# A change to a kernel

A Trainium2 kernel in raw Bass. Each change is traced through the code before it is run; then its result is given, and at the end why.

## The inputs

From the reference program:

~~~python
kernel_name = 'mk_macaron_d2_jaxref_r8_c91a48'
~~~

The reference program's inputs, by name, type and shape:

~~~text
L0_attn_x: float32 [2, 1024, 256]
L0_attn_w_qkv: float32 [6144, 256]
L0_attn_w_out: float32 [256, 2048]
L0_ffn_w_gate_up: float32 [2048, 256]
L0_ffn_w_proj: float32 [256, 1024]
L1_attn_W_Q: float32 [256, 256]
L1_attn_W_K: float32 [256, 256]
L1_attn_W_V: float32 [256, 256]
L1_ffn_gate_w: float32 [8, 256]
L1_ffn_gate_b: float32 [8]
L1_ffn_W1: float32 [8, 128, 256]
L1_ffn_W2: float32 [8, 256, 128]
L1_ffn_W3: float32 [8, 128, 256]
L1_ffn_Ws1: float32 [128, 256]
L1_ffn_Ws2: float32 [256, 128]
L1_ffn_Ws3: float32 [128, 256]
~~~

## The kernel

This version passes the check below. Parts that the changes do not touch are left out, as marked.

~~~python
import math
from collections import namedtuple
import numpy as np
import concourse.bass as bass
from concourse import mybir
from concourse.alu_op_type import AluOpType as ALU
B, S, D = 2, 1024, 256
P = 128
TT = S // P
DC = D // P
HALF = 512
NHALF = S // HALF
TPH = HALF // P
# ... lines 14 to 33 left out
    half = D // 2
# ... lines 35 to 49 left out
class Signal:
    def __init__(self, sem, stages, per_pair, per_head, first):
        self.sem, self.stages, self.per_pair, self.per_head, self.first = sem, stages, per_pair, per_head, first
    def at(self, b, n):
        done = 0
        for count, chunk in self.stages:
            if 0 < n <= count:
                return done + ((n - 1) // chunk * B + b) * chunk + (n - 1) % chunk + 1
            done, n = done + B * count, n - count
        raise ValueError(n)
    def before(self, b, stage):
        return sum(B * count for count, _ in self.stages[:stage]) + b * self.stages[stage][0]
# ... lines 62 to 65 left out
def build_program(nc, x, w_qkv, w_out, w_gu, w_proj, W_Q, W_K, W_V, gate_w, gate_b, W1, W2, W3, Ws1, Ws2, Ws3,
# ... lines 67 to 78 left out
        t = nc.alloc_sbuf_tensor_at(name, list(shape), dt, offset=place["at"])
# ... lines 80 to 151 left out
        for part, groups, at in (("gu", NG_GU, of_gu), ("p", NG_P, of_p)):
# ... lines 153 to 246 left out
    X_STAGES = [(TT, TT), (HEADS * TT, 2 * TT), (TT, TT), (NX * TT, NX * TT), (TT, TT), (NX * TT, NX * TT)]
    LN_X = [FFN_X[0], ATT_X, FFN_X[1], MOE_X[0], RET_X, MOE_X[1]]
    NLN = len(LN_X)
    def x_final(b, l, t):
        if l in (4, NLN):
            return x_added.before(0, l - 1) + TPH * down_no[NX - 1, NHALF * b + t // TPH] + t % TPH + 1
        return x_added.at(b, LN_X[l] - TT + t + 1)
# ... lines 254 to 264 left out
    SLOTS = 2 * TT
# ... lines 266 to 332 left out
    LN_SIDE = {"first": (1, 1), "last": (0, 2), "tail": (0, 2)}
# ... lines 334 to 347 left out
    with ctx:
# ... lines 349 to 352 left out
        bank = [two_banks[i // 2][:, (i % 2) * HALF:(i % 2 + 1) * HALF] for i in range(8)]
# ... lines 354 to 364 left out
        x_added = signal("x_added", X_STAGES, SLOTS, first=B * TT)
# ... lines 366 to 369 left out
        xT_psum, xT_hi_done, xT_done = (signal(n, NLN * NHALF * DC, stages=NLN) for n in ("xT_psum", "xT_hi_done", "xT_done"))
# ... lines 371 to 389 left out
        r_qhi, r_qlo = signal("r_qhi", 8), signal("r_qlo", 8)
# ... lines 391 to 412 left out
        o_hi_done, o_lo_done = signal("o_hi_done", 0, BLOCKS), signal("o_lo_done", 0, BLOCKS)
        op_psum = signal("op_psum", 0, 8)
        SETUP_GU = [(c, r0) for r0 in range(0, 2 * FT, 4) for c in range(DC)]
        SETUP_BANK = [2, 3, 4, 5]
        GU_BY_V = (5, 7)
        N_GU = len(SETUP_GU)
        N_WP = FT // 2
        N_GU_ACT, N_GU_V = N_GU - len(GU_BY_V), len(GU_BY_V)
        SQ_FIRST, SQ_AT = 2, [(1, 0), (1, 1), (1, 2), (1, 3), (1, 4), (2, 0), (2, 1), (2, 2), (2, 3), (2, 4)]
        N_SETUP_ACT, N_SETUP_V = 1 + N_GU_ACT + N_WP // 2, N_GU_V + N_WP // 2
        N_ROUTER = 20
        LN_GROUPS = NHALF * DC
        UPS = ([(0, 0), (1, 0), (0, 1), (1, 1), (2, 0), (2, 1), (0, 2), (1, 2), (2, 2), (0, 3), (1, 3), (2, 3)]
               + [(e, c) for e in (3, 4, 5) for c in range(QUARTERS)]
               + [(e, c) for h in range(B) for e in (6, 7, 8) for c in (2 * h, 2 * h + 1)])
        up_no = {u: i for i, u in enumerate(UPS)}
        NU = len(UPS)
        DOWNS = ([(0, 0), (1, 0), (0, 1), (1, 1), (2, 0), (2, 1), (0, 2), (0, 3), (1, 2), (1, 3), (2, 2), (2, 3)] + UPS[12:])
        down_no = {d: i for i, d in enumerate(DOWNS)}
        FIRST_DOWN, TWO_DOWNS = 6, (18, 22, 26, 28)
        downs_after, at_down = [], 0
        for i in range(NU):
            count = 0 if i < FIRST_DOWN else 2 if i in TWO_DOWNS else 1
            downs_after.append(range(at_down, at_down + count))
# ... lines 437 to 443 stand in the diff
        LN_AFTER = next(i for i in range(NU) if LAST_OF_FIRST in downs_after[i])
        assert LN_AFTER + 4 < NU
        assert sorted(DOWNS) == sorted(UPS)
        RET_QK = [(m, half) for half in range(NHALF) for m in range(2)]
        N_RET_SPLIT = 5
        MIX_BANK = [(4, 5, 6, 7, 4, 5, 6, 7), (4, 5, 6, 7, 4, 5, 2, 3)]
        SCORES_FIRST, SCORES_LN = 6, 8
        RET_STEPS = [(nh, mt, max(0, mt - nh * TPH) * P) for nh in range(NHALF) for mt in range((nh + 1) * TPH)]
        block = ctx.enter_context(nc.Block())
        w_qkv_v = w_qkv.rearrange("(m n r p) d -> m n p r d", m=3, r=2, p=P)
        w_out_v = w_out.rearrange("(c p) (n o) -> n p c o", p=P, o=2 * HD)
        @block.sync
        def _(sp):
            for i in range(2):
                sp.dma_start(of_part(raw, i).rearrange("p (r g) k -> p r (g k)", r=FT),
                             w_gu[i * FF:(i + 1) * FF].rearrange("(r p) d -> p r d", p=P)).then_inc(w_in[i].sem, 16)
            sp.dma_start(raw[1][:].rearrange("p (r g) k -> p r (g k)", r=DC),
                         w_proj.rearrange("(r p) h -> p r h", p=P)).then_inc(w_in[2].sem, 16)
            sp.dma_start(ident[:], t_ident).then_inc(consts_in.sem, 16)
            sp.dma_start(small[:], t_small).then_inc(consts_in.sem, 16)
            sp.dma_start(ones_all[:], t_ones).then_inc(consts_in.sem, 16)
            sp.dma_start(l_ones[:], t_ones[0:3]).then_inc(consts_in.sem, 16)
            sp.dma_start(X[:, 0], x[0].rearrange("(t p) d -> p t d", p=P)).then_inc(x_in[0].sem, 16)
            sp.dma_start(gw_raw[:], gate_w).then_inc(consts_in.sem, 16)
# ... lines 468 to 538 left out
            sp.wait_ge(x_added.sem, x_added.before(0, 3))
# ... lines 540 to 547 left out
            for b in range(B):
                dst = out.rearrange("b (h t p) d -> b h p t d", p=P, h=NHALF)[b:b + 1]
                for half in range(NHALF):
                    sp.wait_ge(x_added.sem, x_final(b, NLN, (half + 1) * TPH - 1))
# ... lines 552 to 555 left out
        def _(pool):
            def rsqrt_ln(b, l, half):
                pool.wait_ge(ln_var.sem, ln_var.at(b, NHALF * l + half + 1))
                tiles = slice(half * TPH, (half + 1) * TPH)
                nc.gpsimd.tensor_tensor(rstd[:, b, tiles], ve[:, b, tiles], neg_half[:, tiles], ALU.pow).then_inc(ln_rstd.sem, 1)
            rsqrt_ln(0, 0, 0)
            def ffn(f, l):
# ... lines 563 to 566 left out
                def sum_squares(s):
# ... lines 568 to 572 left out
                    elif phase >= 2:
# ... lines 574 to 580 left out
                rsqrt_ln(0, l, 1)
                for s in range(NS):
                    phase, ht = s // FT, s % FT
                    if phase and ht == SQUARES_AFTER:
                        if phase < 3:
                            rsqrt_ln(1, l, phase - 1)
                        else:
                            rsqrt_ln(0, l + 1, 1)
# ... lines 589 to 596 left out
                    if phase == 2 and ht == 4:
                        rsqrt_ln(0, l + 1, 0)
# ... lines 599 to 613 left out
            def attention_pair(body, base):
# ... lines 615 to 628 left out
                for s in range(SLOTS if has_slots(body) else 1):
# ... lines 630 to 636 left out
                    elif has_before(body):
# ... lines 638 to 643 left out
                    if body == "last" and s == 8:
                        rsqrt_ln(0, 2, 0)
            def attention():
# ... lines 647 to 653 left out
                for half in range(NHALF):
                    rsqrt_ln(1, 1, half)
                attention_pair("first", 0)
                attention_pair("second", 1)
                for p in range(2, NP - 1):
                    attention_pair("odd" if p % B else "even", p)
                attention_pair("last", NP - 1)
                attention_pair("tail", NP)
            def experts(m, l):
                rsqrt_ln(1, l, 0)
                rsqrt_ln(1, l, 1)
                for i, (e, c) in enumerate(UPS):
                    slot = (m * NX + e) % LAG
                    pool.wait_ge(mo_hi_done.sem, mo_hi_done.in_head(m, i + 1))
                    nc.gpsimd.tensor_tensor(mT_lo[:, slot, c, :], mo_h[:, i % 2, :], mT_hi[:, slot, c, :],
                                            ALU.subtract).then_inc(mo_lo_done.sem, 1)
                    if m == 0 and i == LN_AFTER:
                        rsqrt_ln(0, l + 1, 0)
                        rsqrt_ln(0, l + 1, 1)
            def rotation(b, groups):
                for g in groups:
                    m, half = RET_QK[g]
                    cols = slice(half * HALF, (half + 1) * HALF)
                    pool.wait_ge(r_cosine_even.sem, r_cosine_even.at(b, g + 1))
                    nc.gpsimd.tensor_tensor(rot[:, g % 2, 0, :], rot[:, g % 2, 0, :], rot[:, g % 2, 1, :], ALU.subtract).then_inc(r_even.sem, 1)
                    for n, (which, chunk) in enumerate(((2, 1), (0, 0))):
                        pool.wait_ge(r_qhi.sem, r_qhi.at(b, 2 * g + n + 1))
                        nc.gpsimd.tensor_tensor(rq_lo[:, m, chunk, cols], rot[:, g % 2, which, :], fl(rq_hi[:, m, chunk, cols]),
# ... lines 682 to 689 stand in the diff
                    nc.gpsimd.tensor_tensor(at_lo[:, mt, c0:], ra_[:, i % 4, c0:], fl(at_hi[:, mt, c0:]),
                                            ALU.subtract).then_inc(r_atlo.sem, 1)
                if b < B - 1:
                    rotation(b + 1, (0, 1))
            ffn(0, 0)
# ... lines 695 to 700 stand in the diff
            experts(1, 5)
        @block.scalar
        def _(act):
            copy = ACT.Copy
            def doubled_abs(i):
                act.wait_ge(w_in[i].sem, 16)
                nc.scalar.activation(of_part(q_abs2, i), of_part(raw, i), ACT.Abs, scale=2.0).then_inc(w_abs[i].sem, 1)
            def bf16_of(i):
                nc.scalar.activation(of_part(q_w, i), of_part(raw, i), copy).then_inc(w_bf16[i].sem, 1)
            def scaled(i):
                act.wait_ge(quant_step[i].sem, 2)
                to, scale = of_part(q_scaled, i), of_part(q_scale, i)
                nc.scalar.activation(to, scale.unsqueeze(2).broadcast_to([P, scale.shape[1], GROUP]), copy).then_inc(w_scaled[i].sem, 1)
            doubled_abs(0)
            doubled_abs(1)
            scaled(0)
            bf16_of(0)
            bf16_of(1)
            act.wait_ge(consts_in.sem, 96)
            nc.scalar.activation(identb[:], ident[:], copy).then_inc(identb_made.sem, 1)
            scaled(1)
            def ln_hi_part(b, l, half, c, src):
                act.wait_ge(xT_psum.sem, xT_psum.at(b, l * LN_GROUPS + half * DC + c + 1))
                nc.scalar.activation(x16[:, b, c, half, 0, :], src, copy).then_inc(xT_hi_done.sem, 1)
            def ln_hi(b, l, half):
                for c in range(DC):
                    ln_hi_part(b, l, half, c, bank[6 + c])
# ... lines 728 to 734 left out
            for i, (c, r0) in enumerate(SETUP_GU):
                if i in GU_BY_V:
                    continue
                if i == N_GU // 2:
                    doubled_abs(2)
                    bf16_of(2)
                    ln_hi(0, 0, 0)
# ... lines 742 to 751 left out
            def ffn(f, l):
# ... lines 753 to 760 left out
                def square(s):
# ... lines 762 to 764 left out
                    elif ht and phase:
# ... lines 766 to 768 left out
                for s in range(NS):
# ... lines 770 to 773 left out
                    if (f, s) == (0, 4):
                        ln_hi(0, l, 1)
# ... lines 776 to 781 left out
                    if f and s == 5:
                        ln_hi(0, l, 1)
                    if f == 0 and (phase, ht) in SQ_AT:
                        weights_squared(SQ_FIRST + SQ_AT.index((phase, ht)))
                    if phase in (1, 2) and ht == 6:
                        ln_hi(1, l, phase - 1)
                    if phase == 3 and ht in (3, 7):
                        ln_hi(0, l + 1, ht // 4)
# ... lines 790 to 814 left out
            def attention_pair(body, base):
# ... lines 816 to 819 left out
                def exponentials(z):
# ... lines 821 to 824 left out
                    elif has_before(body):
# ... lines 826 to 828 left out
                def probs_hi(z):
# ... lines 830 to 832 left out
                    elif has_before(body):
                        act.wait_ge(pt_in[z % 4].sem, of(pt_in[z % 4], 32 * BLOCKS, -1))
                    nc.scalar.activation(Ph[:, z % 4, :], Pm[:, (base * SLOTS + z) % 3, :], copy).then_inc(ph_done.sem, 1)
                def out_hi(w, d):
# ... lines 837 to 839 left out
                    elif has_before(body):
# ... lines 841 to 850 left out
                def side_work(side):
# ... lines 852 to 855 left out
                    elif side.name == "w":
                        weights_hi(side.i, src, of_head(w_psum, W_ORDER.index(side.i) + 1, side.d))
                    elif side.name == "v":
                        values_hi((base + side.d) % 2, side.i, src, of(v_psum, side.i + 1, side.d))
                    elif side.name == "ln":
                        of_x, l = LN_SIDE[body]
                        ln_hi_part(of_x, l, side.i // DC, side.i % DC, src)
                    elif side.name == "wo":
# ... lines 864 to 918 left out
            def experts(m, l):
# ... lines 920 to 938 left out
                for i in range(NU):
# ... lines 940 to 942 left out
                    if i == 2:
                        ln_hi(1, l, 0)
                    if i in (2, 10):
                        router_exponential(i // 10)
                    if i == 5:
                        ln_hi(1, l, 1)
                    if m == 0 and i == NU - 2:
                        ln_hi(0, l + 1, 0)
                    if i in WEIGHTS_AFTER:
                        expert_weights_hi(q0 + WEIGHTS_AFTER[i])
                    if m == 0 and i in (14, 19, 22):
                        retention_weights_hi((14, 19, 22).index(i))
                if m == 0:
                    ln_hi(0, l + 1, 1)
            def retention_weights_hi(part):
                act.wait_ge(ret_in.sem, 16 * 3)
                if part == 2:
                    nc.scalar.activation(r_hi[:, part], r_raw[:, part], copy, scale=l_inv[:, 2:3]).then_inc(r_hi_done.sem, 1)
                    return
                raw = r_raw[:, part].rearrange("p c (i two) -> p c i two", two=2)
                for odd in range(2):
                    nc.scalar.activation(r_hi[:, part, :, odd * P:(odd + 1) * P], raw[:, :, :, odd], copy,
                                         scale=l_inv[:, 2:3]).then_inc(r_hi_done.sem, 1)
            def rotation(b, groups):
                for g in groups:
                    m, half = RET_QK[g]
                    for n, (which, chunk, sig) in enumerate(((2, 1, r_odd), (0, 0, r_even))):
                        act.wait_ge(sig.sem, sig.at(b, g + 1))
                        nc.scalar.activation(rq_hi[:, m, chunk, half * HALF:(half + 1) * HALF], rot[:, g % 2, which, :],
                                             copy).then_inc(r_qhi.sem, 1)
            def retention(b, l):
                def v_hi(t):
                    act.wait_ge(r_v_ready.sem, r_v_ready.at(b, t + 1))
                    nc.scalar.activation(rv_hi[:, t, :], bank[4 + t % 4][:, 0:D], copy).then_inc(r_vhi.sem, 1)
# ... lines 977 to 993 stand in the diff
                else:
                    expert_weights_hi(NX)
                    expert_weights_hi(NX + 1)
            ffn(0, 0)
# ... lines 998 to 1004 stand in the diff
        @block.vector
        def _(dve):
            nc.disable_value_cache = True
            def ln_statistics(b, l, t):
                if l:
                    dve.wait_ge(x_added.sem, x_final(b, l, t))
                nc.vector.bn_stats(stats[:, b, t, :], X[:, b, t, :]).then_inc(ln_stats.sem, 1)
            def ln_variance(b, l, half):
                step = [(NHALF * l + half) * N_LN_STEPS]
                tiles = slice(half * TPH, (half + 1) * TPH)
                def done(ins):
                    step[0] += 1
                    ins.then_inc(ln_step.sem, 1)
                def joined():
                    dve.wait_ge(ln_step.sem, ln_step.at(b, step[0]))
                mean_e, m2_e, mean_o, m2_o = (stats[:, b, tiles, i] for i in (1, 2, 4, 5))
                mean_, dev_, ve_ = (x[:, b, tiles] for x in (mean, dev, ve))
                dve.wait_ge(ln_stats.sem, ln_stats.at(b, l * TT + (half + 1) * TPH))
                done(nc.vector.tensor_tensor(mean_, mean_e, mean_o, ALU.add))
                done(nc.vector.tensor_tensor(dev_, mean_e, mean_o, ALU.subtract))
                done(nc.vector.tensor_tensor(ve_, m2_e, m2_o, ALU.add))
                joined()
                done(nc.vector.tensor_scalar(mean_, mean_, 0.5, None, ALU.mult))
                done(nc.vector.scalar_tensor_tensor(dev_, dev_, 0.25, dev_, ALU.mult, ALU.mult))
                done(nc.vector.tensor_scalar(ve_, ve_, 1.0 / D, LN_EPS, ALU.mult, ALU.add))
                joined()
                nc.vector.tensor_tensor(ve_, ve_, dev_, ALU.add).then_inc(ln_var.sem, 1)
# ... lines 1032 to 1039 left out
            def ln_lo(b, l, half):
                for c in range(DC):
                    ln_lo_part(b, l, half, c, bank[6 + c])
# ... lines 1043 to 1074 left out
            ln_variance(0, 0, 0)
# ... lines 1076 to 1080 left out
            ln_lo(0, 0, 0)
# ... lines 1082 to 1087 left out
            ln_variance(0, 0, 1)
# ... lines 1089 to 1147 left out
            def ffn(f, l):
# ... lines 1149 to 1166 left out
                def add(phase, j):
# ... lines 1168 to 1172 left out
                    nc.vector.scalar_tensor_tensor(X[:, b, t, :], src[:, 0:D], inv05[:, t:t + 1], X[:, b, t, :],
                                                   ALU.mult, ALU.add).then_inc(x_added.sem, 1)
                    ln_statistics(b, l + 1, t)
                for s in range(NS):
# ... lines 1177 to 1185 left out
                    if (f, s) == (0, 4):
                        ln_lo(0, l, 1)
# ... lines 1188 to 1204 left out
                    if f and s == 0:
                        ln_variance(0, l, 1)
                    if f and s == 1:
                        ln_normalise(0, l, 1)
                    if f and s == 5:
                        ln_lo(0, l, 1)
                    if phase in (1, 2) and ht == 6:
                        ln_lo(1, l, phase - 1)
                    if phase == 2 and ht == 4:
                        ln_variance(0, l + 1, 0)
                    if phase == 2 and ht == 7:
                        ln_normalise(0, l + 1, 0)
                    if phase == 3:
                        if ht == 1:
                            ln_variance(0, l + 1, 1)
                        if ht == 3:
                            ln_lo(0, l + 1, 0)
                        if ht == 7:
                            ln_lo(0, l + 1, 1)
# ... lines 1224 to 1231 left out
                    if phase in (1, 2) and ht == 1:
                        ln_variance(1, l, phase - 1)
# ... lines 1234 to 1274 left out
            def attention_pair(body, base):
# ... lines 1276 to 1291 left out
                def second_part(side):
# ... lines 1293 to 1297 left out
                    elif side.name == "w":
                        weights_lo(side.i, src, of_head(w_hi_done, W_ORDER.index(side.i) + 1, side.d))
                    elif side.name == "v":
                        values_lo((base + side.d) % 2, side.i, src, of(v_hi_done, side.i + 1, side.d))
                    elif side.name == "ln":
                        of_x, l = LN_SIDE[body]
                        ln_lo_part(of_x, l, side.i // DC, side.i % DC, src)
                    elif side.name == "wo":
# ... lines 1306 to 1309 left out
                def add_head(side):
                    dve.wait_ge(op_psum.sem, of(op_psum, side.i + 1, side.d))
                    dve.wait_ge(rinv_done.sem, of(rinv_done, side.i // 2 + 1, side.d))
                    for j in range(2):
                        q = 2 * side.i + j
                        t = q % TT
                        of_x = (base + side.d) % B
                        nc.vector.scalar_tensor_tensor(X[:, of_x, t, :], bank[side.bank][:, j * D:(j + 1) * D], rinv[:, q:q + 1],
                                                       X[:, of_x, t, :], ALU.mult, ALU.add).then_inc(x_added.sem, 1)
                        if body in ("last", "tail") and side.d < 0 and q >= TT:
                            ln_statistics(of_x, 2, t)
                for s in range(SLOTS if has_slots(body) else TAIL):
# ... lines 1322 to 1341 left out
                    if body == "last" and s == 7:
                        ln_variance(0, 2, 0)
                    if body == "last" and s == 9:
                        ln_normalise(0, 2, 0)
            def attention():
# ... lines 1347 to 1362 left out
                ln_variance(1, 1, 0)
                dve.wait_ge(qk_lo.sem, pre(qk_lo, 1))
                rope_add(2, bank[4], pre)
                ln_variance(1, 1, 1)
# ... lines 1367 to 1424 left out
            def experts(m, l):
# ... lines 1426 to 1432 left out
                def add(n):
                    e, c = DOWNS[n]
                    b, half = c // NHALF, c % NHALF
                    for i in range(2):
                        dve.wait_ge(mo_down.sem, mo_down.in_head(m, 2 * n + i + 1))
                        src = bank[down_bank[n] + i]
                        for j in range(2):
                            t = half * TPH + 2 * i + j
                            weight = dw05[:, b, t, e:e + 1] if e < NE else mo_back05[:]
                            nc.vector.scalar_tensor_tensor(X[:, b, t, :], src[:, j * D:(j + 1) * D], weight, X[:, b, t, :],
                                                           ALU.mult, ALU.add).then_inc(x_added.sem, 1)
# ... lines 1444 to 1446 left out
                for half in range(NHALF):
                    ln_variance(1, l, half)
                for i in range(NU):
# ... lines 1450 to 1453 left out
                        router_best(0, m)
                    if i == 3:
                        ln_lo(1, l, 0)
                    if i == 4:
                        router_second(0, m)
                    if i == 6:
                        ln_lo(1, l, 1)
                    for n in downs_after[i]:
                        add(n)
                    if i == 10:
                        router_best(1, m)
                    if i == 11:
                        router_second(1, m)
                    if m == 0 and i == LN_AFTER:
                        for half in range(NHALF):
                            ln_variance(0, l + 1, half)
                    if m == 0 and LN_AFTER < i <= LN_AFTER + 4:
                        k = i - LN_AFTER - 1
                        ln_normalise(0, l + 1, k // 2, range(2 * (k % 2), 2 * (k % 2) + 2))
                    if m == 0 and i == NU - 1:
                        ln_lo(0, l + 1, 0)
                    if i in WEIGHTS_AFTER:
                        expert_weights_lo(q0 + WEIGHTS_AFTER[i])
                    if m == 0 and i in (14, 19, 22):
                        retention_weights_lo((14, 19, 22).index(i))
                for n in TRAILING:
                    add(n)
                if m == 0:
                    ln_lo(0, l + 1, 1)
            def retention_weights_lo(part):
                if part == 2:
                    dve.wait_ge(r_hi_done.sem, N_RET_SPLIT)
                    nc.vector.scalar_tensor_tensor(r_lo[:, part].rearrange("p c o -> p (c o)"), r_raw[:, part].rearrange("p c o -> p (c o)"),
                                                   l_inv[:, 2:3], r_hi[:, part].rearrange("p c o -> p (c o)"), ALU.mult,
                                                   ALU.subtract).then_inc(r_lo_done.sem, 1)
                    return
                raw = r_raw[:, part].rearrange("p c (i two) -> p c i two", two=2)
                for odd in range(2):
                    cols = slice(odd * P, (odd + 1) * P)
                    dve.wait_ge(r_hi_done.sem, 2 * part + odd + 1)
                    nc.vector.scalar_tensor_tensor(r_lo[:, part, :, cols], raw[:, :, :, odd], l_inv[:, 2:3], r_hi[:, part, :, cols],
                                                   ALU.mult, ALU.subtract).then_inc(r_lo_done.sem, 1)
            def rotation(b, groups):
                for g in groups:
                    m, half = RET_QK[g]
                    cols = slice(half * HALF, (half + 1) * HALF)
                    cosine, sine = xpos[:, 2 * m, cols], xpos[:, 2 * m + 1, cols]
                    even, odd, to = bank[2 * (g % 2)], bank[2 * (g % 2) + 1], rot[:, g % 2]
                    if (b, g) == (0, 0):
                        dve.wait_ge(tables_in.sem, 16 * 5)
                    dve.wait_ge(r_odd_ready.sem, r_odd_ready.at(b, g + 1))
                    if g >= 2:
                        dve.wait_ge(r_qlo.sem, r_qlo.at(b, 2 * (g - 1)))
                    elif b:
                        dve.wait_ge(r_qlo.sem, r_qlo.at(b - 1, 8))
                    nc.vector.tensor_tensor(to[:, 1, :], odd, sine, ALU.mult).then_inc(r_sine_odd.sem, 1)
                    dve.wait_ge(r_sine_odd.sem, r_sine_odd.at(b, g + 1))
                    nc.vector.tensor_tensor(odd, odd, cosine, ALU.mult).then_inc(r_cosine_odd.sem, 1)
                    dve.wait_ge(r_even_ready.sem, r_even_ready.at(b, g + 1))
                    nc.vector.tensor_tensor(to[:, 2, :], even, sine, ALU.mult).then_inc(r_sine_even.sem, 1)
                    nc.vector.tensor_tensor(to[:, 0, :], even, cosine, ALU.mult).then_inc(r_cosine_even.sem, 1)
                    dve.wait_ge(r_sine_even.sem, r_sine_even.at(b, g + 1))
                    dve.wait_ge(r_cosine_odd.sem, r_cosine_odd.at(b, g + 1))
                    nc.vector.tensor_tensor(to[:, 2, :], odd, to[:, 2, :], ALU.add).then_inc(r_odd.sem, 1)
            def retention(b, l):
                def v_lo(t):
                    dve.wait_ge(r_vhi.sem, r_vhi.at(b, t + 1))
                    nc.vector.tensor_tensor(rv_lo[:, t, :], bank[4 + t % 4][:, 0:D], fl(rv_hi[:, t, :]), ALU.subtract).then_inc(r_vlo.sem, 1)
                def decayed(i):
                    nh, mt, c0 = RET_STEPS[i]
                    dve.wait_ge(r_s_ready.sem, r_s_ready.at(b, i + 1))
                    if i >= 4:
                        dve.wait_ge(r_atlo.sem, r_atlo.at(b, i - 3))
                    elif b:
                        dve.wait_ge(r_atlo.sem, r_atlo.at(b - 1, RS))
                    j0 = nh * HALF + c0 - mt * P
                    nc.vector.scalar_tensor_tensor(ra_[:, i % 4, c0:], bank[i % 4][:, c0:], rs_back[:], decay[:, j0:j0 + HALF - c0],
                                                   ALU.mult, ALU.mult).then_inc(r_decayed.sem, 1)
                def add(t):
                    dve.wait_ge(r_out.sem, r_out.at(b, t + 1))
                    nc.vector.scalar_tensor_tensor(X[:, b, t, :], bank[MIX_BANK[b][t]][:, 0:D], l_back[:, 2:3], X[:, b, t, :],
# ... lines 1535 to 1542 stand in the diff
                for t in range(TPH, TT):
                    v_lo(t)
                rotation(b, (3,))
                for i in range(RS):
                    decayed(i)
                    if i in (1, 3):
                        ln_normalise(of_x, l_next, i // 2)
# ... lines 1550 to 1556 stand in the diff
                    rotation(b + 1, (0, 1))
                for t in range(TPH, TT):
                    add(t)
                    if t >= TPH + 2 and b == B - 1:
                        expert_weights_lo(NX + t - TPH - 2)
            ffn(0, 0)
# ... lines 1563 to 1568 stand in the diff
            experts(1, 5)
        @block.tensor
        def _(pe):
            nc.disable_value_cache = False
            def split3(to, hi, lo, rhs_hi, rhs_lo, first, last):
                nc.tensor.matmul(to, hi, rhs_hi, start=first, stop=False)
                nc.tensor.matmul(to, hi, rhs_lo, start=False, stop=False)
                return nc.tensor.matmul(to, lo, rhs_hi, start=False, stop=last)
            def transpose_part(b, l, half, c, to):
                for j in range(TPH):
                    t = half * TPH + j
                    if c == 0:
                        pe.wait_ge(xn_ready.sem, xn_ready.at(b, l * TT + t + 1))
                    last = nc.tensor.transpose(to[:, j * P:(j + 1) * P], XN[:, t, c * P:(c + 1) * P], ident[:])
                last.then_inc(xT_psum.sem, 1)
            def transpose_x(b, l, half):
                for c in range(DC):
                    transpose_part(b, l, half, c, bank[6 + c])
            pe.wait_ge(consts_in.sem, 96)
            for c in range(DC):
                last = nc.tensor.transpose(bank[0][:, c * NE:(c + 1) * NE], gw_raw[:, c * P:(c + 1) * P], ident[0:NE, 0:NE])
            last.then_inc(setup_T.sem, 1)
            def transposed_sum(to, groups, i):
                for n, q in enumerate((q_w, q_diff)):
                    last = nc.tensor.matmul(to, q[i][:, groups:groups + 2, :].rearrange("p g k -> p (g k)"), identb[:], start=n == 0, stop=n == 1)
# ... lines 1594 to 1614 left out
            def x_ready(b, l, half):
                pe.wait_ge(xT_done.sem, xT_done.at(b, l * LN_GROUPS + DC * (half + 1)))
            def ffn(f, l):
# ... lines 1618 to 1622 left out
                def up(s):
                    phase, ht = s // FT, s % FT
                    b, half = PHASES[phase]
                    if ht == 0:
                        x_ready(b, l, half)
# ... lines 1628 to 1639 left out
                def squares(phase):
                    pe.wait_ge(sq_added.sem, sq_added.in_head(f, (phase + 1) * (FT - 1)))
                    if phase:
                        pe.wait_ge(x_added.sem, x_added.before(0, l) + TPH * phase)
# ... lines 1644 to 1647 left out
                def down(phase, j):
                    n, half, rows = phase * TPH + j, phase % NHALF, slice(j * P, (j + 1) * P)
                    to = bank[4 + j % 2]
                    if phase == len(PHASES) - 1:
                        to = bank[END_BANKS[f][j]]
                        if j == 1 and f == 0:
                            x_ready(0, l + 1, 1)
                    if n >= 2 and (phase < len(PHASES) - 1 or j == 0):
                        pe.wait_ge(x_added.sem, x_added.before(0, l) + n - 1)
# ... lines 1657 to 1673 left out
                for s in range(NS):
# ... lines 1675 to 1679 left out
                    if s == (4 if f else 3):
                        if f:
                            pe.wait_ge(x_added.sem, x_added.before(0, l))
# ... lines 1683 to 1689 left out
                    if phase == 3 and ht == 6:
                        x_ready(0, l + 1, 0)
# ... lines 1692 to 1707 left out
                else:
                    x_ready(0, l + 1, 1)
# ... lines 1710 to 1738 left out
            def attention_pair(body, base):
# ... lines 1740 to 1743 left out
                def scores_of(z):
# ... lines 1745 to 1749 left out
                    elif has_before(body):
# ... lines 1751 to 1758 left out
                def times_v(part, d):
                    w, quarter = part // 4, part % 4
                    hw = slice(w // 2 * HD, (w // 2 + 1) * HD)
                    if quarter == 0:
                        if w >= 2:
                            pe.wait_ge(o_lo_done.sem, of(o_lo_done, w - 1, d))
                        elif has_before(body):
# ... lines 1766 to 1774 left out
                def bank_free(after):
                    name, d, i = after
                    if name == "op":
                        pe.wait_ge(x_added.sem, of(x_added, 2 * (i + 1), d))
                    elif name == "qk":
                        pe.wait_ge(rope_sum.sem, of(rope_sum, i + 1, d))
                    elif name == "v":
                        pe.wait_ge(v_lo_done.sem, of(v_lo_done, i + 1, d))
                    elif name == "w":
                        pe.wait_ge(w_lo_done.sem, of_head(w_lo_done, W_ORDER.index(i) + 1, d))
                    elif name == "ln":
                        of_x, l = LN_SIDE[body]
                        pe.wait_ge(xT_done.sem, xT_done.at(of_x, l * LN_GROUPS + i + 1))
                    else:
                        pe.wait_ge(wo_lo_done.sem, of_head(wo_lo_done, 1, d))
                def side_work(side):
                    to, d, i = bank[side.bank], side.d, side.i
                    bank_free(side.after)
                    if side.name == "qk":
                        pe.wait_ge(w_lo_done.sem, of_head(w_lo_done, W_ORDER.index(QKO[i % 4] // 2) + 1, d))
                        if body == "first" and d:
                            x_ready(1, 1, QKO[i % 4] % 2)
                        project((base + d) % B, i, to)
                    elif side.name == "v":
                        pe.wait_ge(w_lo_done.sem, of_head(w_lo_done, 3, d))
                        values((base + d) % B, i, to)
                    elif side.name == "w":
                        pe.wait_ge(a_in[i].sem, of_head(a_in[i], 16, d))
                        weights(i, to)
                    elif side.name == "ln":
                        of_x, l = LN_SIDE[body]
                        transpose_part(of_x, l, i // DC, i % DC, to)
                    elif side.name == "wo":
# ... lines 1808 to 1830 left out
            def attention():
                def pre(sig, i):
                    return sig.in_pair(0, i)
                x_ready(0, 1, 0)
# ... lines 1835 to 1838 left out
                pe.wait_ge(x_added.sem, x_added.before(0, 1))
# ... lines 1840 to 1842 left out
                x_ready(0, 1, 1)
# ... lines 1844 to 1868 left out
            def experts(m, l):
                q0, x0 = m * NX, x_added.before(0, l)
                def up(i):
# ... lines 1872 to 1875 left out
                    if e == 0 and b:
                        x_ready(b, l, half)
# ... lines 1878 to 1884 left out
                def down(n):
# ... lines 1886 to 1890 left out
                    if n == LATE_DOWNS[0]:
                        pe.wait_ge(mo_wlo.sem, 2 * (q0 + WEIGHTS_AFTER[17] + 1))
                    if n == LATE_DOWNS[1]:
                        pe.wait_ge(mo_wlo.sem, 2 * (q0 + WEIGHTS_AFTER[20] + 1))
                    if n == LATE_DOWNS[2]:
                        pe.wait_ge(mo_wlo.sem, 2 * (q0 + WEIGHTS_AFTER[24] + 1))
                    for i in range(2):
                        if down_before[n] is not None:
                            pe.wait_ge(x_added.sem, x0 + 4 * down_before[n] + 2 * (i + 1))
                        for j in range(2):
                            rows = slice((2 * i + j) * P, (2 * i + j + 1) * P)
                            last = split3(bank[down_bank[n] + i][:, j * D:(j + 1) * D], mT_hi[:, slot, c, rows], mT_lo[:, slot, c, rows],
# ... lines 1903 to 1915 left out
                x_ready(0, l, 1)
                pe.wait_ge(gw_split.sem, 2)
                for i in range(NU):
                    up(i)
                    if i == 0:
                        pe.wait_ge(x_added.sem, x0)
# ... lines 1922 to 1927 left out
                    if i == 5:
                        x_ready(1, l, 0)
# ... lines 1930 to 1932 left out
                    if i == 7:
                        x_ready(1, l, 1)
                    if i == 8:
                        pe.wait_ge(mo_wlo.sem, 2 * (q0 + 4))
                        logits(1)
                    if i == 9:
                        logits_back(1)
                    if i == 13:
                        pe.wait_ge(router_step.sem, router_step.at(1, m * N_ROUTER + 1))
                    if i == 20:
                        pe.wait_ge(x_added.sem, x0 + 4 * (LATE_DOWNS[0] + 1))
                    if i == 24:
                        pe.wait_ge(x_added.sem, x0 + 4 * (LATE_DOWNS[1] + 1))
                    if i in WEIGHTS_AFTER:
                        expert_weights(q0 + WEIGHTS_AFTER[i])
                    if m == 0 and i == NU - 2:
                        pe.wait_ge(x_added.sem, x0 + 4 * (LATE_DOWNS[3] + 1))
                        transpose_x(0, l + 1, 0)
                for n in TRAILING:
                    down(n)
                    if m == 0 and n == TRAILING[0]:
                        x_ready(0, l + 1, 0)
                        transpose_x(0, l + 1, 1)
            def rotation(b, groups):
                for g in groups:
# ... lines 1958 to 1963 stand in the diff
                        pe.wait_ge(r_odd.sem, r_odd.at(b, g - 1))
                    elif b:
                        pe.wait_ge(r_decayed.sem, r_decayed.at(b - 1, RS - 2 + 2 * g))
                    for chunk, sig in ((1, r_odd_ready), (0, r_even_ready)):
                        cols = slice(chunk * P, (chunk + 1) * P)
                        for c in range(DC):
                            last = split3(bank[2 * (g % 2) + chunk], r_hi[:, m, c, cols], r_lo[:, m, c, cols],
                                          x16[:, b, c, half, 0, :], x16[:, b, c, half, 1, :], c == 0, c == DC - 1)
                        last.then_inc(sig.sem, 1)
            def retention(b, l):
# ... lines 1974 to 1979 stand in the diff
                                      c == 0, c == DC - 1)
                    last.then_inc(r_v_ready.sem, 1)
                def scores(i):
                    nh, mt, c0 = RET_STEPS[i]
                    c0 = min(c0, HALF - 2 * P)
                    if i >= 4:
# ... lines 1986 to 1992 stand in the diff
                                      c == 0, c == DC - 1)
                    last.then_inc(r_s_ready.sem, 1)
                def mix(t):
                    nh = t // TPH
                    if t < TPH:
                        pe.wait_ge(r_vlo.sem, r_vlo.at(b, TT))
                    elif t < TPH + 2:
                        pe.wait_ge(x_added.sem, x_added.at(b, RET_X + t - 3))
                    elif t == TPH + 2 and b < B - 1:
                        x_ready(of_x, l_next, 1)
                    else:
                        pe.wait_ge(r_decayed.sem, r_decayed.at(b, RS))
                    q = slice(t % TPH * P, (t % TPH + 1) * P)
                    for mt in range(t + 1):
                        pe.wait_ge(r_atlo.sem, r_atlo.at(b, nh * TPH + mt + 1))
                        last = split3(bank[MIX_BANK[b][t]][:, 0:D], at_hi[:, mt, q], at_lo[:, mt, q], rv_hi[:, mt, :], rv_lo[:, mt, :],
# ... lines 2009 to 2016 stand in the diff
                for t in range(TPH, TT):
                    values_of(t)
                rotation(b, (3,))
                for i in range(SCORES_FIRST):
                    scores(i)
                for t in range(TPH):
                    mix(t)
                for i in range(SCORES_FIRST, SCORES_LN):
                    scores(i)
                pe.wait_ge(x_added.sem, x_added.at(b, RET_X + TPH))
                transpose_x(of_x, l_next, 0)
                for i in range(SCORES_LN, RS):
                    scores(i)
                x_ready(of_x, l_next, 0)
                transpose_x(of_x, l_next, 1)
                if b < B - 1:
                    rotation(b + 1, (0, 1))
                for t in range(TPH, TT):
                    mix(t)
                    if t >= TPH + 2 and b == B - 1:
                        if t == TPH + 2:
                            x_ready(of_x, l_next, 1)
                        expert_weights(NX + t - TPH - 2)
            ffn(0, 0)
# ... lines 2041 to 2043 left out
            rotation(0, (0, 1))
# ... lines 2045 to 2063 left out
~~~

## The check

Each version is built for the chip and then run in the instruction-level simulator with its race detector on. The run must end, and the outputs must be finite and agree with the reference within bounds. A version can fail by a data race, a semaphore race, a deadlock, NaN or inf, wrong values, a read of memory that it has not written, or a refusal by the build. The simulator fills memory that was never written with NaN and refuses most reads of bytes that still belong to an earlier tile.

## Change 1, to the kernel above

~~~diff
--- before.py
+++ after.py
@@ -437,7 +437,7 @@
             at_down += count
         TRAILING = range(at_down, NU)
         LATE_DOWNS = [downs_after[i][1] for i in TWO_DOWNS]
-        down_bank = [6 if n in LATE_DOWNS else 4 for n in range(NU)]
+        down_bank = [6 if n in LATE_DOWNS else 2 if n == NU - 1 else 4 for n in range(NU)]
         down_before = [max([k for k in range(n) if down_bank[k] == down_bank[n]], default=None) for n in range(NU)]
         WEIGHTS_AFTER = {0: 2, 7: 3, 13: 4, 15: 5, 17: 6, 20: 7, 24: 8}
         LAST_OF_FIRST = down_no[NX - 1, 1]
@@ -682,8 +682,9 @@
                                                 ALU.subtract).then_inc(r_qlo.sem, 1)
             def retention(b, l):
                 of_x, l_next = ((1, l), (0, l + 1))[b]
-                for half in range(NHALF):
-                    rsqrt_ln(of_x, l_next, half)
+                if b:
+                    for half in range(NHALF):
+                        rsqrt_ln(of_x, l_next, half)
                 rotation(b, (2, 3))
                 for i, (nh, mt, c0) in enumerate(RET_STEPS):
                     pool.wait_ge(r_athi.sem, r_athi.at(b, i + 1))
@@ -695,6 +696,8 @@
             attention()
             ffn(1, 2)
             experts(0, 3)
+            for half in range(NHALF):
+                rsqrt_ln(1, 4, half)
             rotation(0, (0, 1))
             for b in range(B):
                 retention(b, 4)
@@ -977,17 +980,19 @@
                 of_x, l_next = ((1, l), (0, l + 1))[b]
                 for t in range(TPH):
                     v_hi(t)
+                if b == 0:
+                    rotation(b, (1,))
                 rotation(b, (2,))
                 for t in range(TPH, TT):
                     v_hi(t)
                 rotation(b, (3,))
                 for i, (nh, mt, c0) in enumerate(RET_STEPS):
+                    if i == SCORES_LN:
+                        ln_hi(of_x, l_next, 0)
                     act.wait_ge(r_decayed.sem, r_decayed.at(b, i + 1))
                     if i == TPH:
                         act.wait_ge(r_out.sem, r_out.at(b, TPH))
                     nc.scalar.activation(at_hi[:, mt, c0:], ra_[:, i % 4, c0:], copy).then_inc(r_athi.sem, 1)
-                    if i == SCORES_LN:
-                        ln_hi(of_x, l_next, 0)
                 ln_hi(of_x, l_next, 1)
                 if b < B - 1:
                     rotation(b + 1, (0, 1))
@@ -998,7 +1003,7 @@
             attention()
             ffn(1, 2)
             experts(0, 3)
-            rotation(0, (0, 1))
+            rotation(0, (0,))
             for b in range(B):
                 retention(b, 4)
             experts(1, 5)
@@ -1535,8 +1540,9 @@
                                                    ALU.mult, ALU.add).then_inc(x_added.sem, 1)
                     ln_statistics(b, l + 1, t)
                 of_x, l_next = ((1, l), (0, l + 1))[b]
-                for half in range(NHALF):
-                    ln_variance(of_x, l_next, half)
+                if b:
+                    for half in range(NHALF):
+                        ln_variance(of_x, l_next, half)
                 for t in range(TPH):
                     v_lo(t)
                 rotation(b, (2,))
@@ -1550,7 +1556,7 @@
                     if i == SCORES_FIRST - 1:
                         for t in range(TPH):
                             add(t)
-                    if i == SCORES_LN + 1:
+                    if i == SCORES_LN:
                         ln_lo(of_x, l_next, 0)
                 ln_lo(of_x, l_next, 1)
                 if b < B - 1:
@@ -1563,6 +1569,8 @@
             attention()
             ffn(1, 2)
             experts(0, 3)
+            for half in range(NHALF):
+                ln_variance(1, 4, half)
             rotation(0, (0, 1))
             for b in range(B):
                 retention(b, 4)
@@ -1958,6 +1966,8 @@
                     m, half = RET_QK[g]
                     if (b, g) == (0, 0):
                         pe.wait_ge(r_lo_done.sem, N_RET_SPLIT)
+                    if (b, g) == (0, 1):
+                        pe.wait_ge(x_added.sem, x_added.before(0, 4))
                     if g % 2 == 0:
                         x_ready(b, 4, half)
                     if g >= 2:
@@ -1974,6 +1984,10 @@
                 def values_of(t):
                     if t >= 4:
                         pe.wait_ge(r_vlo.sem, r_vlo.at(b, t - 3))
+                    elif b:
+                        pe.wait_ge(x_added.sem, x_added.before(b, l) - 3 + t)
+                    if t == TPH:
+                        x_ready(b, l, 1)
                     half, rows = t // TPH, slice(t % TPH * P, (t % TPH + 1) * P)
                     for c in range(DC):
                         last = split3(bank[4 + t % 4][:, 0:D], x16[:, b, c, half, 0, rows], x16[:, b, c, half, 1, rows], r_hi[:, 2, c, :], r_lo[:, 2, c, :],
@@ -1986,7 +2000,7 @@
                         pe.wait_ge(r_decayed.sem, r_decayed.at(b, i - 3))
                     else:
                         pe.wait_ge(r_odd.sem, r_odd.at(b, 3 + i // 2))
-                    pe.wait_ge(r_qlo.sem, r_qlo.at(b, 4 * (nh + 1)))
+                    pe.wait_ge(r_qlo.sem, r_qlo.at(b, 4 if nh == 0 else 6 if mt < TPH else 8))
                     keys, cols = slice(mt * P, (mt + 1) * P), slice(nh * HALF + c0, (nh + 1) * HALF)
                     for c in range(DC):
                         last = split3(bank[i % 4][:, c0:], rq_hi[:, 1, c, keys], rq_lo[:, 1, c, keys], rq_hi[:, 0, c, cols], rq_lo[:, 0, c, cols],
@@ -2009,8 +2023,8 @@
                                       mt == 0, mt == t)
                     last.then_inc(r_out.sem, 1)
                 of_x, l_next = ((1, l), (0, l + 1))[b]
-                pe.wait_ge(x_added.sem, x_added.before(b, l))
-                x_ready(b, l, 1)
+                if b == 0:
+                    pe.wait_ge(x_added.sem, x_added.before(b, l) - 4)
                 for t in range(TPH):
                     values_of(t)
                 rotation(b, (2,))
~~~

### Trace

1. Hunks in order.
- `down_bank`: the last down moves from banks 4/5 to banks 2/3; `down_before` follows.
- Pool: `rsqrt_ln(1, 4, half)` moves from `retention(0)` to just after `experts(0, 3)`.
- Scalar: `rotation` g=1 of b=0 moves behind `v_hi(0..3)`; `ln_hi(of_x, l_next, 0)` moves ahead of the `r_decayed` wait at i=8.
- Vector: `ln_variance(1, 4, half)` moves after `experts(0, 3)`; `ln_lo(of_x, l_next, 0)` moves from i=9 to i=8.
- Tensor `rotation`: new wait on `x_added` for (0, 1).
- Tensor `values_of`: new waits for b=1, and `x_ready(b, l, 1)` at t=4.
- Tensor `scores`: smaller `r_qlo` counts.
- Tensor `retention`: `before(b, l)` becomes `before(b, l) - 4` for b=0 only, and `x_ready(b, l, 1)` at the start goes away.

2. Down numbering. The three lists in `UPS` hold 12 each, so NU = 36. Downs start at i=6, with two at 18, 22, 26 and 28. By i=35, 34 downs are issued and `TRAILING = range(34, 36)`. `LATE_DOWNS` comes to 13, 18, 23, 26. Down 35 alone has bank 2, so `down_before[35]` is None and no `x_added` wait guards its banks. Who used 2/3 last? The bank choice in `up` is left out, as is the wait at the head of `down`. Down 35 consumes the product of up 35, because both lists share their tail. `mT_lo` is made from `mo_h` after `mo_hi_done`, so a wait on that product would close the reads of up 35's banks. The printed lines show no fault here.

3. Next writer of banks 2/3: `rotation(0, (0, 1))`, g=1, to `bank[2 * (g % 2) + chunk]`. The new wait is `x_added.before(0, 4)`, the total through stage 3, and add(35) completes that total. This closes bank 2/3 after down 35. g=0 writes banks 0/1, which down 35 never touches.

4. LN for b=1 moved on both engines. Vector still issues the variance of (0, 4) during `experts(0)` at `LN_AFTER`, then that of (1, 4). `ln_var` and `ln_rstd` therefore count in the same order. Pool waits on `ln_var.at` first. `ln_variance` waits for `ln_stats`, whose producers for b=1 are in the expert adds just before. Closed.

5. Scalar order. `v_hi(0..3)` needs `r_v_ready` from `values_of(0..3)`. Does Tensor wait on anything behind scalar's g=1? For b=0 these values carry no `r_qhi` or `r_qlo` wait, so scalar reaches `rotation(b, (1,))`. Pool then gets `r_qhi` 3 and 4. Vector's g=2 needs `r_qlo.at(0, 2)`, which is g=0's work, and g=3 needs 4. No cycle is formed.

6. `ln_hi` at i=8. Tensor issues scores 0..7, then waits for `RET_X + TPH`, met by `add(0..3)` on Vector after decayed(5). The transposes follow, so scalar's `ln_hi` needs nothing from its own at_hi(8). Vector's decayed(8) needs score 8, which waits for decayed count 5 and `r_qlo`. RS = 4 + 8 = 12, and scores 9..11 need decayed counts 6..8, all available before Vector's `ln_lo`. Closed.

7. `r_qlo` counts. RET_QK gives g=0 (m0, half 0), g=1 (m1, half 0), g=2 (m0, half 1), g=3 (m1, half 1). Queries of half 1 with keys of half 0 need 6 increments; keys of half 1 need 8; nh=0 needs 4. The new expression gives exactly these.

8. b=1 values. t=0..3 wait for `before(1, 4) - 3 + t`. The eight adds of b=0 raise the count from before(1,4)-8 to before(1,4). The add of tile 4+t gives before - 8 + 5 + t = before - 3 + t, and `MIX_BANK[0][4 + t]` is bank 4+t. Exact. The layer-norm readers of banks 6/7 for (1, 4, 1) are closed by `x_ready(of_x, l_next, 1)` in `mix(6)`, which precedes in Tensor order.

9. b=0 values. `values_of(t)` writes `bank[4 + t % 4]`. Banks 4/5 were last used by down 34, and `before(0, 4) - 4` means 35 downs added, so t=0,1 are closed. Banks 6/7 are a different matter. In `experts(0)`, after down 34, Tensor runs `transpose_x(0, l + 1, 1)`, which writes `bank[6 + c]`. The readers are scalar's `ln_hi(0, l + 1, 1)` and Vector's `ln_lo(0, l + 1, 1)`. Both are issued last in their `experts(0)`; Vector's comes after `for n in TRAILING: add(n)`.

10. Which Tensor wait covers those readers before `values_of(2)` writes bank 6? The old start held `x_ready(b, l, 1)`, that is `xT_done.at(0, 4 * 4 + 4)`, and it is removed. Waits still passed from the transposes on:
- down 35's own waits, whose head lines are left out; the add(35) that must precede `ln_lo` on Vector itself follows that down.
- `rotation` g=0: `r_lo_done` (satisfied by i=22 work) and `x_ready(0, 4, 0)`, i.e. xT_done groups 1 and 2 only.
- g=1: `x_added.before(0, 4)`, met by add(35), which Vector issues before `ln_lo(0, 4, 1)`.
- `retention`: `before - 4`, already met.
- `values_of(0..3)`: t < 4 and b = 0, so none; the new `x_ready` comes at t = 4.
Groups 3 and 4 are never waited for.

11. Could in-order execution close it? Vector signals add(35) first and reads banks 6/7 afterwards, so the signal says nothing about that read. Tensor program order covers only its own writes. The first wait that implies the read is `values_of(4)`'s `r_vlo` or `x_ready`, both after the writes. `v_hi`/`v_lo` on the readers' queues do not hold Tensor back. About 24 rotation matmuls plus two values stand between, which makes the overlap unlikely in time but orders nothing. The Trainium skill's PSUM page asks for semaphore guarding by bank and quadrant, since the engines run independently.

12. Other moved access: `values_of(0..3)` read `x16` half 0, covered by `x_ready(b, 4, 0)` in `rotation`; half 1 is covered at t=4.

13. Weighing. The counts, the b=1 waits and the reordered scalar work close. The unclosed place is `values_of(2)` and `values_of(3)` of b=0 against `ln_hi`/`ln_lo(0, 4, 1)` on banks 6 and 7: a write after read with no ordering wait, present on every schedule as an unordered pair. The forecast is that the race detector reports it; wrong values would need the slip to happen in time, and no cycle was found.

Verdict before the run: it fails with a data race (chance of passing: 9 in 100).

### Result

The version failed with a data race.

~~~text
PsumBankConflict: PSUM bank conflict (core 0): PE WRITE(banks3) and the earlier Activation READ(banks3) both use PSUM bank 6, partitions 0-31, and nothing orders them: the earlier instruction is Activation instruction #1436 and engine PE is only synchronized with Activation instructions through #1435.
Prior Instruction I-6700 : ACT Activation wait:S[xT_psum]>=35 out=[dt.float16@x16_52_set+1024:[[8192, 128], [1, 512]]] in=[dt.float32@banks3_set:[[1024, 128], [1, 512]], 0, 1, 0] func=ActivationFunctionType.Copy  update:S[xT_hi_done]++1
Current Instruction I-21871 :  PE Matmult out=[dt.float32@banks3_set:[[1024, 128], [1, 256]]] in=[dt.float16@r_hi_162_set+1024:[[1536, 128], [1, 256]], dt.float16@x16_52_set+256:[[8192, 128], [1, 128]]] start_tensor_calc=True stop_tensor_calc=False tile_size=(128, 128) tile_position=(0, 0) 
~~~

## Trying a fix

Step 10 already found this. `xT_psum>=35` is the `ln_hi(0, 4, 1)` read of bank 6; I-21871, reading `x16` at +256 and `r_hi` at +1024, is `values_of(2)` for b=0. PE is synchronized only through Activation #1435, one short of #1436.

~~~diff
--- before.py
+++ after.py
@@ -1987,5 +1987,5 @@
                     elif b:
                         pe.wait_ge(x_added.sem, x_added.before(b, l) - 3 + t)
-                    if t == TPH:
+                    if t == (TPH if b else 2):
                         x_ready(b, l, 1)
                     half, rows = t // TPH, slice(t % TPH * P, (t % TPH + 1) * P)
~~~

For b=0 the `xT_done` wait now precedes the writes of banks 6 and 7 and still precedes the reads of `x16` half 1. Its producers end `experts(0, 3)` and need only transposes already issued, so no cycle forms. For b=1 the wait in `mix(6)` covers both banks, and t=4 stays. The remaining risk is a later fault hidden by this one, perhaps in the reordered rotation or scores; their counts close on recounting. Chance of passing: 86 in 100.

The patched version passed the check.

The pass confirms the placement of the wait, though the patched version was not run on a chip. It cures the fault. `values_of(2)` needs only group 19 but waits for group 20, so its overlap with bank 7's readers goes. The `b == 0` wait in `retention` is another place. The forecast's "For b=1 the wait in `mix(6)` covers both banks" holds for the layer-norm reads only; `x_added` covers the later adds.

## Why change 1 failed

A quadrant of a PSUM bank may be rewritten by Tensor only when a wait, direct or through a chain of other waits, orders the write after the last readers of that bank and quadrant on Scalar and Vector. The rule comes from the message, and the Trainium skill's PSUM page agrees; it says colliding accesses corrupt data, but whether the two overlap in time on a chip is not run. Before the change, `x_ready(b, l, 1)` at the start of `retention` protected these lines.

The trace in hindsight. The forecast of a data race was right, and steps 9 and 10 decided it.

One wording in step 10 goes too far: "Groups 3 and 4 are never waited for." `x_ready(b, l, 1)` at `t == TPH` waits for them, though only after banks 6 and 7 are written, as step 11 says. Step 11 in turn names the wrong first wait: Tensor runs `rotation(b, (2,))` between `values_of(3)` and `values_of(4)`, and at g=2 its `x_ready(b, 4, half)` has half 1 and already waits for group 20. That wait also comes after the writes of banks 6 and 7, so the verdict does not change.

Step 2 rests on the left-out bank choice in `up`. The Vector read and bank 7 are the same fault; the patched version's wait at t=2 covers both. Its pass leaves no race reported in the places that steps 2 to 8 examine.

To carry over. When a blanket wait at the head of a phase is split into later, narrower ones, list each PSUM bank the phase writes and check that a wait covering that bank's last readers stands before its first write, not merely before the first read of the data the wait was named for.
